# A change to a kernel

A Trainium2 kernel in raw Bass. Each change is traced through the code before it is run; then its result is given, and at the end why.

## The inputs

From the reference program:

~~~python
kernel_name = 'mk_prb_d1_jaxref_r8_eb7d6d'
~~~

The reference program's inputs, by name, type and shape:

~~~text
L0_attn_x: float32 [4, 1024, 128]
L0_attn_norm_g: float32 [128]
L0_attn_norm_b: float32 [128]
L0_attn_qw: float32 [128, 128]
L0_attn_kw: float32 [128, 128]
L0_attn_vw: float32 [128, 128]
L0_attn_ow: float32 [128, 128]
L0_attn_ob: float32 [128]
L0_attn_ffn_norm_g: float32 [128]
L0_attn_ffn_norm_b: float32 [128]
L0_attn_w1: float32 [256, 128]
L0_attn_b1: float32 [256]
L0_attn_w2: float32 [128, 256]
L0_attn_b2: float32 [128]
L0_ffn_wqkv: float32 [2, 128, 1536]
L0_ffn_q_scale: float32 [2, 64]
L0_ffn_k_scale: float32 [2, 64]
L0_ffn_wo: float32 [2, 512, 128]
L0_ffn_ln_g: float32 [2, 128]
L0_ffn_ln_b: float32 [2, 128]
L0_ffn_w1: float32 [2, 128, 682]
L0_ffn_b1: float32 [2, 682]
L0_ffn_w2: float32 [2, 341, 128]
L0_ffn_b2: float32 [2, 128]
~~~

## The kernel

This version passes the check below. Parts that the changes do not touch are left out, as marked.

~~~python
from contextlib import ExitStack
import concourse.bass as bass
import numpy as np
from concourse import mybir
F32 = mybir.dt.float32
BF16 = mybir.dt.bfloat16
ALU = mybir.AluOpType
ACT = mybir.ActivationFunctionType
AX = mybir.AxisListType
P = 128
NB = 4
T = 1024
NT = T // P
D = 128
RH, RD = 16, 8
BL = 32
NBL = P // BL
NG = 4
DEPTH = 2
H, DH = 8, 64
INNER = H * DH
WIN = 64
# ... lines 23 to 27 left out
C_ID, C_GRP, C_GQ, C_GK, C_BD, C_VM, C_CAUSAL = 0, 128, 256, 384, 512, 640, 768
C_HM = C_CAUSAL + BL
C_GM, C_SD = C_HM + NG, C_HM + 2 * NG
C_END = C_SD + 1
MASK_END = 3 * P + WIN
def constants():
# ... lines 34 to 66 left out
    before = (i[:WIN, None] <= i[None, :WIN])
# ... lines 68 to 74 left out
def need(eng, sem, value):
    if isinstance(value, int) and value <= 0:
        return
    eng.wait_ge(sem, value)
def program(nc, a, out):
    with ExitStack() as ctx:
        def sb(name, shape, dt=F32):
            return ctx.enter_context(nc.sbuf_tensor(name, shape, dt))
        def sem(name):
            return ctx.enter_context(nc.semaphore(name))
        cst = sb("cst", [P, C_END])
        ident = cst[:, C_ID:C_ID + P]
        group_avg = cst[:, C_GRP:C_GRP + P]
        causal = cst[:, C_CAUSAL:C_CAUSAL + BL]
        decay_q = cst[:, C_GQ:C_GQ + P]
        decay_k = cst[:, C_GK:C_GK + P]
        same_head = cst[:, C_BD:C_BD + P].rearrange("p (c n) -> p c n", c=NBL)
        value_mask = cst[:, C_VM:C_VM + BL].rearrange("p (h d) -> p h d", h=NG)
        place_mask = cst[:, C_HM:C_HM + NG]
        group_mask = cst[:, C_GM:C_GM + NG]
# ... lines 95 to 114 left out
        aT = sb("aT", [P, 8, P])
# ... lines 116 to 136 left out
        m1 = sb("m1", [P, 2, 2 * INNER])
# ... lines 138 to 146 left out
        prT = sb("prT", [P, H, P])
# ... lines 148 to 151 left out
        lmv = sb("lmv", [P, NB, 2])
        lbst = sb("lbst", [P, NB, 6])
        lvar = sb("lvar", [P, NB])
        lrs = sb("lrs", [P, NB])
        hn = sb("hn", [P, NB, D])
        hs = hn
# ... lines 158 to 160 left out
        xa = sb("xa", [P, NB, P])
        asq = sb("asq", [P, P])
        ass = sb("ass", [P, 2, 2])
        ars = sb("ars", [P, 2, 2])
        aqk = sb("aqk", [P, 2, 2, P])
        avm = sb("avm", [P, 2, NBL, P])
        aqkT = sb("aqkT", [P, 2, 2, P])
        araw = pr[:, :, :, :].rearrange("p u h n -> p (u h) n")[:, 0:8, :]
# ... lines 169 to 176 stand in the diff
        value_weights = aT[:, 2, :].rearrange("p (g h d) -> p g h d", g=NG, h=NG)
# ... lines 178 to 194 stand in the diff
        memset_done, mask_done = sem("memset_done"), sem("mask_done")
        xn_act, shift_done = sem("xn_act"), sem("shift_done")
        xst_done, st_done, var_done, rstd_done, xn_done, xnt_mm, xnt_ev, cs_done = (
# ... lines 198 to 200 left out
        gn = [{n: sem(f"gn{k}_{n}") for n in ("agg", "dve", "mm", "var", "rs", "done")} for k in range(2)]
        LS = {n: sem(n) for n in (
            "qk_mm", "v_mm", "sq_done", "ss_done", "mul_done", "max_ss", "rn_done", "add_done",
            "qkn_done", "t_mm", "t_ev", "v_ev", "s_mm", "mx_done", "sub_done", "exp_done",
            "pt_mm", "pt_ev", "o_mm", "rec_done", "o_done", "ot_mm", "ot_ev", "wo_mm", "xr_carried", "xr_done", "hs",
            "ln_mm", "ln_bst", "ln_st", "ln_eps", "ln_rs", "hn_done", "hnt_mm", "hnt_ev", "ag_mm", "gelu_done",
            "hf_done", "w2_mm", "x2_done")}
        h_ld = [sem(f"h_ld{b}") for b in range(NB)]
        v_top = [sem(f"v_top{b}") for b in range(NB)]
# ... lines 210 to 216 stand in the diff
        out_steps = out.rearrange("b (t p) d -> t p b d", p=P)
        block = ctx.enter_context(nc.Block())
        def need_apart(eng, sem, value):
            if isinstance(value, int):
                return need(eng, sem, value)
            register = eng.to_reg(value)
            eng.wait_ge(cst_ld, 32)
            eng.wait_ge(sem, register)
        def counted(eng, value):
            return value if isinstance(value, int) else eng.to_reg(value)
        def step_count(step):
            return NT * step[0] + step[1]
        def count(step, b):
            return NB * step_count(step) + b
# ... lines 231 to 236 left out
        def is_start(step):
            return step[0] == 0 and is_first(step)
# ... lines 239 to 256 left out
        def sp_shift(sp, step, b):
            src = xnT if step[0] == 0 else x2T
            for rows, back in ((slice(0, 64), 0), (slice(64, P), 1)):
                col0 = step[1] * P + 1 - back
# ... lines 261 to 314 left out
        def pool_slot(eng, new, old, ff, k):
# ... lines 316 to 322 left out
            if k == 0 and ff and ff[0] == 1:
                need_apart(eng, S["hs"], 2 * step_count(ff) + 2)
                if old:
# ... lines 326 to 334 stand in the diff
            block = block_tile(ff) if k == 2 else None
            if block is not None:
                for j in range(2):
                    eng.wait_ge(G["decayed"], 2 * block + j + 1)
                    eng.tensor_scalar(gg[:, j, :], gg[:, j, :], 1.0, 1.0, ALU.add, ALU.mult).then_inc(G["floor"], 1)
            if new:
                n = count(new, k)
# ... lines 342 to 344 left out
            if block is not None:
                for j in range(2):
                    eng.wait_ge(G["inverse"], 2 * block + j + 1)
                    eng.tensor_tensor(afh[:, j, :], afh[:, j, :], gg[:, j, :], ALU.mult).then_inc(G["silu"], 1)
        def pool_norm(eng, n, k):
            S = LS
            need_apart(eng, S["ss_done"], n + 1)
            eng.tensor_scalar(rn[:, k % 2, :], ss[:, k % 2, :], 1e-24, None, ALU.max).then_inc(S["max_ss"], 1)
            eng.wait_ge(S["max_ss"], n + 1)
            eng.tensor_tensor(rn[:, k % 2, :], rn[:, k % 2, :], half_neg[:, 0:2 * H], ALU.pow).then_inc(S["rn_done"], 1)
        def pool_ln(eng, step):
            S, ct = LS, step_count(step)
            need_apart(eng, S["ln_st"], NB * ct + NB)
            eng.tensor_scalar(lvar[:, :], lmv[:, :, 1], EPS, None, ALU.add).then_inc(S["ln_eps"], 1)
            eng.wait_ge(S["ln_eps"], ct + 1)
            eng.tensor_tensor(lrs[:, :], lvar[:, :], half_neg[:, 0:NB], ALU.pow).then_inc(S["ln_rs"], 1)
        def pool_add(eng, n, k):
            S = LS
            eng.wait_ge(S["mul_done"], 2 * n + 2)
            eng.tensor_tensor(m1[:, k % 2, :], m1[:, k % 2, :], m2[:, :], ALU.add).then_inc(S["add_done"], 1)
        def pool_scale(eng, n, k):
            S = LS
            eng.wait_ge(S["add_done"], n + 1)
            eng.wait_ge(S["rn_done"], n + 1)
            need(eng, S["t_mm"], 2 * (n - 1))
            eng.tensor_tensor(qkn[:, k % 2, :].rearrange("p (h d) -> p h d", d=DH),
                              m1[:, k % 2, :].rearrange("p (h d) -> p h d", d=DH),
                              rn[:, k % 2, :].unsqueeze(2).broadcast_to([P, 2 * H, DH]),
                              ALU.mult).then_inc(S["qkn_done"], 1)
        def pool_retention_norm(eng, t, b):
            n = 4 * t + b
            need_apart(eng, A["sqq"], 2 * n + 2)
            eng.tensor_scalar(ars[:, b % 2, :], ass[:, b % 2, :], 1e-24, None, ALU.max).then_inc(A["floor"], 1)
            eng.wait_ge(A["floor"], n + 1)
            eng.tensor_tensor(ars[:, b % 2, :], ars[:, b % 2, :], half_neg[:, 0:2], ALU.pow).then_inc(A["rs"], 1)
# ... lines 380 to 392 stand in the diff
            pool_state(eng, t)
        def pool_state(eng, t):
            eng.wait_ge(A["y_mm"], 4 * t + 4)
            eng.tensor_tensor(state[:, :, :], state[:, :, :], state_decay.unsqueeze(2).broadcast_to([P, NB, BL]),
# ... lines 397 to 403 stand in the diff
            need(eng, A["st_mm"], n - 1)
# ... lines 405 to 414 stand in the diff
            eng.tensor_tensor(grs[:, :], gtmp[:, 0, :], half_neg[:, 0:NB], ALU.pow).then_inc(g["rs"], 1)
        @block.gpsimd
        def _(eng):
            eng.memset(half_neg[:, :], -0.5).then_inc(memset_done, 1)
            eng.memset(state[:, :, :], 0.0).then_inc(memset_done, 1)
            eng.memset(avm[:, :, :, :], 0.0).then_inc(memset_done, 1)
            eng.memset(vx[:, :, :, :], 0.0).then_inc(memset_done, 1)
# ... lines 422 to 440 left out
            def rotary_table(l, g):
                eng.tensor_tensor(rope[l][:, :, g, :], tab[:, :, g, :],
                                  gain[l][:, g, :].unsqueeze(1).broadcast_to([P, NT, DH]),
                                  ALU.mult).then_inc(rope_done, 1)
                for s in range(2):
                    eng.tensor_tensor(rope[l][:, :, 2 + g, 32 * s:32 * s + 32], tab[:, :, 2 + g, 32 * s:32 * s + 32],
                                      gain[l][:, g, 32 - 32 * s:64 - 32 * s].unsqueeze(1).broadcast_to([P, NT, 32]),
                                      ALU.mult).then_inc(rope_done, 1)
# ... lines 449 to 463 left out
            place = (ACT.Gelu, ACT.Exp).index(function)
            eng.activation(warm[:, place:place + 1], half_neg[:, 0:1], function)
        def act_slot(eng, new, old, ff, k):
# ... lines 467 to 476 stand in the diff
                eng.wait_ge(S["t_mm"], 2 * m + 1)
                if not is_start(step):
                    eng.wait_ge(k_kept[b], 16 * step_count(step))
                eng.activation(kT[b][:, :, 0:P], pT[:, 512:1024].rearrange("p (c n) -> p c n", c=4), ACT.Copy).then_inc(S["t_ev"], 1)
                eng.wait_ge(S["t_mm"], 2 * m + 2)
                eng.activation(qT[:, :, :], pT[:, 0:512].rearrange("p (c n) -> p c n", c=4), ACT.Copy).then_inc(S["t_ev"], 1)
            if new:
                eng.wait_ge(S["v_mm"], n + 1)
                if not is_start(new):
                    eng.wait_ge(v_kept[k], 16 * step_count(new))
                eng.activation(vown[k][:, :, 0:DH], pV[:, :].rearrange("p (h d) -> p h d", h=H), ACT.Copy).then_inc(S["v_ev"], 1)
            weighted = at(new, old, k - 3)
            if weighted:
                eng.wait_ge(S["pt_mm"], weighted[2] + 1)
                eng.activation(prT[:, :, :], pT[:, :].rearrange("p (h n) -> p h n", h=H), ACT.Copy).then_inc(S["pt_ev"], 1)
            if k > 0:
                act_output(eng, old, k)
# ... lines 494 to 501 stand in the diff
                act_load_table(eng, ACT.Gelu)
                if ff[0] == 1:
                    eng.wait_ge(G["silu"], 2 * ff[1] + 2)
                act_gelu(eng, ff, 0)
            if new:
                eng.wait_ge(S["qk_mm"], n + 1)
                need(eng, S["ss_done"], n)
                eng.activation(sq[:, :], pQK[:, :], ACT.Square).then_inc(S["sq_done"], 1)
            if k == 0:
# ... lines 511 to 514 left out
                    act_gelu(eng, ff, 2)
                if ff and old:
# ... lines 517 to 533 stand in the diff
        def act_shift_residual(eng, step):
            S = LS
            eng.wait_ge(S["xr_done"], count(step, NB - 1) + 1)
            need(eng, S["hnt_mm"], step_count(step))
            eng.activation(hs[0:64, :, :], xr[0:64, :, 1:1 + P], ACT.Copy).then_inc(S["hs"], 1)
            eng.activation(hs[64:P, :, :], xr[64:P, :, 0:P], ACT.Copy).then_inc(S["hs"], 1)
        def act_exp(eng, b, n):
            eng.wait_ge(LS["sub_done"], n + 1)
            eng.activation(pr[:, b % 2, :, :], pr[:, b % 2, :, :], ACT.Exp).then_inc(LS["exp_done"], 1)
        def act_output(eng, step, b):
            if step:
                eng.wait_ge(LS["ot_mm"], count(step, b) + 1)
                bank = pV if b == 0 else pM
                eng.activation(oT[:, :, :], bank[:, :].rearrange("p (c n) -> p c n", c=4), ACT.Copy).then_inc(LS["ot_ev"], 1)
        def act_gelu(eng, step, k):
            S, l, ct, m = LS, step[0], step_count(step), CHUNKS[k][1]
            eng.wait_ge(S["ag_mm"], NC * ct + k + 1)
            if k >= 2:
# ... lines 552 to 596 stand in the diff
            for b in range(NB):
                eng.activation(xa[:, b, :], x1T[:, b, bass.ds(t * P, P)], ACT.Identity, bias=gsh[1][:, b:b + 1],
                               scale=gsc[1][:, b:b + 1]).then_inc(G["xa"], 1)
        def act_block_decay(eng, step, t):
            eng.wait_ge(LS["hf_done"], NC * step_count(step) + NC)
# ... lines 602 to 605 left out
        def _(eng):
# ... lines 607 to 621 left out
            for g, n in enumerate(("q_scale", "k_scale")):
                for l in range(DEPTH):
                    eng.dma_start(gain[l][:, g, :], a["L0_ffn_" + n][l:l + 1, :].broadcast_to([P, DH])).then_inc(gain_ld, 16)
# ... lines 625 to 630 left out
            for g in range(2):
                eng.wait_ge(awt_mm, g + 1)
                eng.activation(aT[:, 4 * g:4 * g + 4, :], pT[:, 512 * g:512 * g + 512].rearrange("p (k n) -> p k n", k=4),
                               ACT.Copy).then_inc(awt_ev, 1)
# ... lines 635 to 659 left out
        def dve_rotate(eng, step, k, weighted, ff=None, normed=None):
            S, (l, t), n = LS, step, count(step, k)
            qk = pQK[:, :].rearrange("p (g h d) -> p g h d", g=2, h=H)
# ... lines 663 to 665 left out
            def turn(m, src, by, shape, **sizes):
                eng.tensor_tensor(m.rearrange(shape, g=2, h=H, **sizes), src, by, ALU.mult).then_inc(S["mul_done"], 1)
            def turn_cos():
                need(eng, S["add_done"], n - 1)
                need(eng, S["qkn_done"], n - 1)
                turn(m1[:, k % 2, :], qk, cos, "p (g h d) -> p g h d", d=DH)
            def turn_sin():
                need(eng, S["add_done"], n)
                turn(m2[:, :], rot, sin, "p (g h s d) -> p g h s d", s=2, d=32)
            def sum_squares():
                need(eng, S["max_ss"], n - 1)
# ... lines 677 to 691 stand in the diff
                dve_hidden(eng, ff, 0)
            eng.wait_ge(S["sq_done"], n + 1)
# ... lines 694 to 696 left out
            if k == NB - 1 and l == 1 and normed:
                dve_ln(eng, normed)
            turn_cos()
# ... lines 700 to 705 stand in the diff
            sc = pS[:, :].rearrange("p (h n) -> p h n", h=H)
            eng.tensor_reduce(mx[:, :], sc, AX.X, ALU.max).then_inc(S["mx_done"], 1)
            eng.wait_ge(S["mx_done"], n + 1)
            eng.tensor_tensor(pr[:, b % 2, :, :], sc, mx[:, :].unsqueeze(2).broadcast_to([P, H, P]),
                              ALU.subtract).then_inc(S["sub_done"], 1)
        def dve_output(eng, n):
# ... lines 712 to 716 left out
            eng.tensor_tensor(o[:, :].rearrange("p (c g d) -> p g c d", g=2, d=DH), po[:, :, :, 0:DH],
                              rec[:, :, :].unsqueeze(3).broadcast_to([P, 2, 4, DH]), ALU.mult).then_inc(S["o_done"], 1)
        def dve_residual(eng, step, b):
# ... lines 720 to 722 left out
            if not is_start(step):
                eng.wait_ge(S["xr_carried"], step_count(step))
            eng.tensor_tensor(xr[:, b, 1:1 + P], (pV if b == 0 else pM)[:, 0:P], src[:, b, bass.ds(t * P + 1, P)],
                              ALU.add).then_inc(S["xr_done"], 1)
        def dve_slot(eng, new, old, ff, k):
            retain = k == NB - 1 and new and new[0] == 0
# ... lines 729 to 755 left out
            if k == 0 and old:
                if ff:
                    eng.wait_ge(LS["x2_done"], step_count(ff) + 1)
# ... lines 759 to 765 left out
        def dve_block_linear(eng, t):
            for j in range(2):
                eng.wait_ge(G["w1_mm"], 2 * t + j + 1)
                eng.tensor_scalar(afh[:, j, :], pQK[:, j * 512:(j + 1) * 512], c("b1a", j), None,
                                  ALU.add).then_inc(G["linear"], 1)
        def dve_block_inverse(eng, t):
            for j in range(2):
                eng.wait_ge(G["floor"], 2 * t + j + 1)
                eng.reciprocal(gg[:, j, :], gg[:, j, :]).then_inc(G["inverse"], 1)
        def dve_ln(eng, step):
# ... lines 776 to 782 stand in the diff
        def dve_ln_apply(eng, step):
# ... lines 784 to 790 stand in the diff
            m, pag = CHUNKS[k][1], ffn_banks[k]
            eng.wait_ge(S["gelu_done"], NC * ct + k + 1)
            eng.scalar_tensor_tensor(out=hf[0:m, k, :], in0=pag[0:m, 0:512], scalar=b1e[0:m, l, 0, k:k + 1],
                                     in1=gg[0:m, k % 2, :], op0=ALU.add, op1=ALU.mult).then_inc(S["hf_done"], 1)
        def dve_ffn_out(eng, step):
            S, (l, t), ct = LS, step, step_count(step)
            eng.wait_ge(S["w2_mm"], ct + 1)
            if l == 1:
                eng.wait_ge(G["blend"], t + 1)
            dst = x2T[:, :, bass.ds(t * P + 1, P)] if l == 0 else fin[:, :, :]
# ... lines 801 to 838 stand in the diff
                                     scalar=c("ob"), in1=xnT[:, :, bass.ds(t * P + 1, P)], op0=ALU.add,
                                     op1=ALU.add).then_inc(A["x1"], 1)
            eng.wait_ge(A["x1"], t + 1)
            for b in range(NB):
                eng.bn_stats(cbst[1][:, b, t, :], x1T[:, b, bass.ds(t * P, P)]).then_inc(A["cs"], 1)
# ... lines 844 to 852 left out
        def group_step(eng, k, value, ins):
            ins.then_inc(gn[k]["dve"], 1)
            eng.wait_ge(gn[k]["dve"], value)
        def dve_group_stats(eng, k):
            for b in range(NB):
                eng.bn_aggr(cmv[:, b, :], cbst[k][:, b, :, :]).then_inc(gn[k]["agg"], 1)
            eng.wait_ge(gn[k]["agg"], NB)
# ... lines 860 to 869 left out
        def dve_group_scale(eng, k, gain_col, bias_col):
            g = gn[k]
            eng.wait_ge(g["rs"], 1)
            group_step(eng, k, 7, eng.tensor_scalar(gsc[k][:, :], grs[:, :], gain_col, None, ALU.mult))
            group_step(eng, k, 8, eng.tensor_tensor(gtmp[:, 1, :], gst[:, 0, :], gsc[k][:, :], ALU.mult))
            eng.tensor_scalar(gsh[k][:, :], gtmp[:, 1, :], -1.0, bias_col, ALU.mult, ALU.add).then_inc(g["done"], 1)
# ... lines 876 to 962 left out
        def pe_scores(eng, step, b, n):
# ... lines 964 to 979 left out
            for j in range(4):
                for g in range(2):
                    r = slice(64 * g, 64 * g + 64)
                    col0 = g * 512 + j * P
# ... lines 984 to 1000 left out
        def pe_values(eng, b, n, turned):
# ... lines 1002 to 1008 left out
            for i in range(H):
                g, j = i // 4, i % 4
                for w in range(2):
                    col0 = g * 512 + j * (DH + 1)
                    mm = eng.matmul(pS[64 * w:64 * w + 64, col0:col0 + DH + 1], prT[:, i, 64 * w:64 * w + 64],
                                    (vown if w else vmix)[b][:, 2 * j + g, :], start=(j == 0), stop=True,
                                    skip_group_check=True)
            mm.then_inc(S["o_mm"], 1)
        def pe_turn_output(eng, n, bank=pM):
            S = LS
            eng.wait_ge(S["o_done"], n + 1)
# ... lines 1020 to 1023 left out
        def pe_wo(eng, l, n, bank=pM):
# ... lines 1025 to 1028 left out
        def pe_slot(eng, new, old, ff, k):
# ... lines 1030 to 1038 left out
            if new:
                l, n = new[0], count(new, k)
                eng.wait_ge(h_ld[k], 32 * step_count(new) + 32)
                need(eng, S["v_ev"], n)
                if k == 1 and old:
# ... lines 1044 to 1049 stand in the diff
                eng.wait_ge(G["xa"], 4 * block + 4)
                for j in range(2):
                    eng.matmul(pQK[:, j * 512:(j + 1) * 512], aT[:, 4 + j, :], xa[:, :, :], start=True,
# ... lines 1053 to 1057 left out
            if k == 0 and ff:
                ct = step_count(ff)
                eng.wait_ge(S["hn_done"], NB * ct + NB)
                for b in range(NB):
                    mm = eng.transpose(pM[:, b * P:(b + 1) * P], hn[:, b, :], ident)
                mm.then_inc(S["hnt_mm"], 1)
            if k > 0 and old:
                if k == 1 and ff:
                    eng.wait_ge(S["x2_done"], step_count(ff) + 1)
# ... lines 1067 to 1074 stand in the diff
            if new:
                need(eng, S["mul_done"], 2 * n)
                if block is not None:
                    eng.wait_ge(G["linear"], 2 * block + 2)
                for g in range(2):
                    mm = eng.matmul(pQK[:, g * 512:(g + 1) * 512], hT[:, k, :], wqkv[:, l, g * 512:(g + 1) * 512],
                                    start=True, stop=True)
# ... lines 1082 to 1088 stand in the diff
                if old:
                    if new:
                        eng.wait_ge(S["v_ev"], n + 1)
                    pe_turn_output(eng, count(old, 0), pV)
# ... lines 1093 to 1103 left out
            if k == 1 and block_ffn:
                eng.wait_ge(S["x2_done"], NT + ff[1] + 1)
                if old:
                    eng.wait_ge(S["xr_done"], count(old, 1) + 1)
                for b in range(NB):
                    mm = eng.transpose(pM[:, b * P:(b + 1) * P], fin[:, b, :], ident)
                mm.then_inc(G["fin_mm"], 1)
            if k == NB - 1 and old and not (new and new[0] == 0):
                pe_ln(eng, old)
        def pe_ln(eng, step):
# ... lines 1114 to 1120 stand in the diff
            for k in chunks:
                lo, m = CHUNKS[k]
                if k == 0:
                    eng.wait_ge(S["hnt_ev"], ct + 1)
                    if weighted:
                        eng.wait_ge(S["pt_ev"], weighted[2] + 1)
# ... lines 1127 to 1134 left out
        def pe_block_out(eng, t):
            eng.wait_ge(G["silu"], 2 * t + 2)
            for j in range(2):
                eng.matmul(pM[:, :], aT[:, 6 + j, :], afh[:, j, :], start=(j == 0), stop=False)
        def pe_ffn_out(eng, step, other):
            S, l, ct = LS, step[0], step_count(step)
            for k, (lo, m) in enumerate(CHUNKS):
                if k == NC - 1:
                    other()
                eng.wait_ge(S["hf_done"], NC * ct + k + 1)
# ... lines 1145 to 1229 stand in the diff
        def pe_group_norm(eng, k):
            eng.wait_ge(gn[k]["dve"], 3)
            eng.matmul((pM, pV)[k][:, 0:2 * NB], group_avg, cst2[:, :, :], start=True, stop=True).then_inc(gn[k]["mm"], 1)
# ... lines 1233 to 1293 left out
~~~

## The check

Each version is built for the chip and then run in the instruction-level simulator with its race detector on. The run must end, and the outputs must be finite and agree with the reference within bounds. A version can fail by a data race, a semaphore race, a deadlock, NaN or inf, wrong values, a read of memory that it has not written, or a refusal by the build. The simulator fills memory that was never written with NaN and refuses most reads of bytes that still belong to an earlier tile.

## Change 1, to the kernel above

~~~diff
--- before.py
+++ after.py
@@ -169,8 +169,7 @@
         state = sb("state", [P, NB, BL])
         vx = sb("vx", [P, 2, NBL, P])
         kx = hidden[:, 0:2 * INNER].rearrange("p (u c j n) -> p u c j n", u=2, c=NBL, j=NG)
-        qx = prT[:, :, :].rearrange("p h n -> p (h n)").rearrange("p (u c g n) -> p u c g n", u=2, c=NBL, g=NG)
-        sm = m1[:, 0, :].rearrange("p (u c g n) -> p u c g n", u=2, c=NBL, g=NG)
+        sm = m1[:, 0, :].rearrange("p (u g c n) -> p u g c n", u=2, c=NBL, g=NG)
         before = sb("before", [P, NB, NBL, BL])
         ayT = gg[:, 0, :]
         afh = avm[:, :, :, :].rearrange("p u c n -> p u (c n)")
@@ -178,17 +177,17 @@
         fin = aqk[:, :, :, :].rearrange("p u g n -> p (u g) n")
         xs = sb("xs", [P, NB, D])
         osb = aqkT[:, :, :, :].rearrange("p u g n -> p (u g) n")
-        pQK = ctx.enter_context(nc.psum_tensor("pQK", [P, 1024], F32))
+        pQS = ctx.enter_context(nc.psum_tensor("pQS", [P, 2048], F32))
+        pQK, pS = pQS[:, 0:1024], pQS[:, 1024:2048]
         pV = ctx.enter_context(nc.psum_tensor("pV", [P, 512], F32))
         pT = ctx.enter_context(nc.psum_tensor("pT", [P, 1024], F32))
-        pS = ctx.enter_context(nc.psum_tensor("pS", [P, 1024], F32))
         pM = ctx.enter_context(nc.psum_tensor("pM", [P, 512], F32))
         ffn_banks = (pT, pS, pT)
         xn_banks = (pM, pV)
-        qkv_banks = (pV[:, :], pT[:, 512:1024])
-        pY = pS[:, 512:1024]
-        def score_bank(b):
-            return pQK[:, 512 * (b % 2):512 * (b % 2) + 512]
+        head_scores = pQS[:, :].rearrange("p (g n) -> p g n", g=NG)[:, :, 0:P].rearrange("p g (c n) -> p g c n", c=NBL)
+        pKV = pT[:, 768:768 + P]
+        def ln_bank(step):
+            return pV if step[0] == 0 and step[1] + 1 < NT else pM
         x_ld = [[sem(f"x_ld{h}_{b}") for b in range(NB)] for h in range(2)]
         cst_ld, tab_ld, aw_ld, wqkv_ld, w1_ld, w_ld, gain_ld, col_ld = (
             sem(n) for n in ("cst_ld", "tab_ld", "aw_ld", "wqkv_ld", "w1_ld", "w_ld", "gain_ld", "col_ld"))
@@ -210,7 +209,7 @@
         v_kept = [sem(f"v_kept{b}") for b in range(NB)]
         k_kept = [sem(f"k_kept{b}") for b in range(NB)]
         A = {n: sem(f"a_{n}") for n in (
-            "xa", "qkv_mm", "sqq", "v", "floor", "rs", "qk", "t_mm", "t_ev", "vx_mm", "vx", "kx", "qx", "st_mm", "sm",
+            "xa", "qkv_mm", "raw", "sqq", "v", "floor", "rs", "qk", "t_mm", "t_ev", "vx_mm", "vx", "kx", "st_mm", "sm",
             "kv_mm", "kvm", "y_mm", "yt", "faded", "state", "ow_mm", "x1", "cs")}
         G = {n: sem(f"g_{n}") for n in ("xa", "w1_mm", "linear", "decayed", "floor", "inverse", "silu", "blend", "fin_mm", "xs", "osb", "out")}
         x_steps = a["L0_attn_x"].rearrange("b (t p) d -> t p b d", p=P)
@@ -326,9 +325,16 @@
                     eng.wait_ge(S["xr_carried"], step_count(old))
                 eng.tensor_tensor(xr[:, :, 1:1 + P], xr[:, :, 1:1 + P], x1T[:, :, bass.ds(ff[1] * P, P)],
                                   ALU.add).then_inc(G["blend"], 1)
-            retain = k == NB - 1 and new and new[0] == 0
-            if retain:
+            if k == 2 and new and new[0] == 0:
+                n = count(new, k)
+                pool_norm(eng, n, k)
                 pool_retention_norm(eng, new[1], 0)
+                pool_add(eng, n, k)
+                return
+            if k == NB - 1 and new and new[0] == 0:
+                pool_retention_norm(eng, new[1], 1)
+                pool_place_keys(eng, new[1], 0)
+                pool_scale(eng, count(new, 2), 2)
                 return
             if old and k == NB - 1:
                 pool_ln(eng, old)
@@ -380,13 +386,13 @@
         def pool_retention(eng, t, old):
             last = NB - 1
             n = count((0, t), last)
-            pool_retention_norm(eng, t, 1)
-            for b in range(NB):
-                pool_mask_qk(eng, t, b)
-                if b + 2 < NB:
-                    pool_retention_norm(eng, t, b + 2)
+            pool_place_keys(eng, t, 1)
+            pool_retention_norm(eng, t, 2)
+            pool_retention_norm(eng, t, 3)
+            pool_place_keys(eng, t, 2)
             if old:
                 pool_ln(eng, old)
+            pool_place_keys(eng, t, 3)
             pool_norm(eng, n, last)
             pool_add(eng, n, last)
             pool_scale(eng, n, last)
@@ -397,7 +403,7 @@
                               ALU.mult).then_inc(A["faded"], 1)
             eng.wait_ge(A["faded"], t + 1)
             eng.tensor_tensor(state[:, :, :], state[:, :, :], before[:, :, NBL - 1, :], ALU.add).then_inc(A["state"], 1)
-        def pool_mask_qk(eng, t, b):
+        def pool_place_keys(eng, t, b):
             n = 4 * t + b
             shape = [P, NBL, NG, BL]
             eng.wait_ge(A["t_ev"], n + 1)
@@ -405,10 +411,6 @@
             eng.tensor_tensor(kx[:, b % 2, :, :, :],
                               aqkT[:, b % 2, 1, :].rearrange("p (c n) -> p c n", c=NBL).unsqueeze(2).broadcast_to(shape),
                               place_mask.unsqueeze(1).unsqueeze(3).broadcast_to(shape), ALU.mult).then_inc(A["kx"], 1)
-            need(eng, A["y_mm"], n - 1)
-            eng.tensor_tensor(qx[:, b % 2, :, :, :],
-                              aqkT[:, b % 2, 0, :].rearrange("p (c n) -> p c n", c=NBL).unsqueeze(2).broadcast_to(shape),
-                              group_mask.unsqueeze(1).unsqueeze(3).broadcast_to(shape), ALU.mult).then_inc(A["qx"], 1)
         def pool_group_norm(eng, k):
             g = gn[k]
             eng.wait_ge(g["var"], 1)
@@ -467,10 +469,7 @@
             S = LS
             if new:
                 n = count(new, k)
-            if k == NB - 1 and new and new[0] == 0:
-                if is_start(new):
-                    eng.wait_ge(gn[0]["done"], 1)
-                act_retention_in(eng, new[1])
+            retained = new[1] if new and new[0] == 0 else None
             turned = at(new, old, k - 2)
             if turned:
                 step, b, m = turned
@@ -494,8 +493,11 @@
             if ff and k == 0:
                 eng.wait_ge(S["hnt_mm"], step_count(ff) + 1)
                 eng.activation(hnT[:, :], pM[:, :], ACT.Copy).then_inc(S["hnt_ev"], 1)
-            if k == NB - 1 and new and new[0] == 0:
-                act_retention_project(eng, new[1], 0)
+            if k == 2 and retained == 0:
+                eng.wait_ge(gn[0]["done"], 1)
+                act_retention_in(eng, 0)
+            if k >= 2 and retained is not None:
+                act_retention_keep(eng, retained, k - 2)
             if k == 0 and turned:
                 act_exp(eng, b, m)
             if k == 0 and ff:
@@ -517,17 +519,17 @@
                     act_load_table(eng, ACT.Exp)
                 if block_tile(ff) is not None:
                     act_block_in(eng, block_tile(ff))
-            if k == NB - 1 and new and new[0] == 0:
-                act_retention_project(eng, new[1], 1)
-            else:
+            if k < NB - 1 or retained is None:
                 if old and k == NB - 1:
                     act_shift_residual(eng, old)
                 if k > 0 and turned:
                     act_exp(eng, b, m)
+            if k == 1 and retained:
+                act_retention_in(eng, retained)
             if k == 1 and block_tile(ff) is not None:
                 act_block_decay(eng, ff, block_tile(ff))
         def act_retention_in(eng, t):
-            need_apart(eng, A["vx_mm"], 4 * t)
+            need_apart(eng, A["qkv_mm"], 4 * t)
             for b in range(NB):
                 eng.activation(xa[:, b, :], xnT[:, b, bass.ds(t * P + 1, P)], ACT.Identity, bias=gsh[0][:, b:b + 1],
                                scale=gsc[0][:, b:b + 1]).then_inc(A["xa"], 1)
@@ -552,45 +554,45 @@
                 eng.wait_ge(S["hf_done"], NC * ct + k - 1)
             eng.activation(gg[0:m, k % 2, :], ffn_banks[k][0:m, 512:1024], ACT.Gelu,
                            bias=b1e[0:m, l, 1, k:k + 1]).then_inc(S["gelu_done"], 1)
-        def act_retention_project(eng, t, b):
+        def act_retention_keep(eng, t, b):
             n = 4 * t + b
-            bank = qkv_banks[b % 2]
             eng.wait_ge(A["qkv_mm"], n + 1)
-            need(eng, A["rs"], n - 1)
-            for g in range(2):
-                need(eng, A["sqq"], 2 * n + g)
-                eng.activation(asq[:, :], bank[:, g * P:(g + 1) * P], ACT.Square,
-                               accum_out=ass[:, b % 2, g:g + 1]).then_inc(A["sqq"], 1)
             need(eng, A["kv_mm"], n - 1)
+            eng.activation(aqk[:, b % 2, :, :], pV[:, 0:2 * P].rearrange("p (g n) -> p g n", g=2),
+                           ACT.Copy).then_inc(A["raw"], 1)
             for c_ in range(NBL):
                 rows = slice(0, (c_ + 1) * BL)
-                copied = eng.activation(avm[rows, b % 2, c_, :], bank[rows, 2 * P:3 * P], ACT.Copy)
+                copied = eng.activation(avm[rows, b % 2, c_, :], pV[rows, 2 * P:3 * P], ACT.Copy)
             copied.then_inc(A["v"], 1)
+        def act_retention_turned(eng, t, b):
+            eng.wait_ge(A["t_mm"], 4 * t + b + 1)
+            eng.activation(aqkT[:, b % 2, :, :], pT[:, 512:768].rearrange("p (g n) -> p g n", g=2),
+                           ACT.Copy).then_inc(A["t_ev"], 1)
         def act_place_values(eng, t, b):
             n = 4 * t + b
-            eng.wait_ge(A["vx_mm"], n + 1)
+            eng.wait_ge(A["vx_mm"], t + 1)
             need(eng, A["y_mm"], n - 1)
             for j in range(NG):
                 rows = slice(BL * j, BL * j + BL)
                 placed = eng.activation(vx[rows, b % 2, :, :].rearrange("p c (g h d) -> p (c g) h d", g=NG, h=NG)[:, :, j, :],
-                                        pT[rows, 0:P].rearrange("p (m d) -> p m d", d=RD), ACT.Copy)
+                                        pT[rows, b * P:(b + 1) * P].rearrange("p (m d) -> p m d", d=RD), ACT.Copy)
             placed.then_inc(A["vx"], 1)
         def act_retention(eng, t, old):
-            for k in range(NB):
-                n = 4 * t + k
-                eng.wait_ge(A["t_mm"], n + 1)
-                need(eng, A["qx"], n - 1)
-                eng.activation(aqkT[:, k % 2, :, :], pM[:, 0:256].rearrange("p (g n) -> p g n", g=2),
-                               ACT.Copy).then_inc(A["t_ev"], 1)
-                if k == 0:
-                    act_exp(eng, 1, count((0, t), 1))
-                act_place_values(eng, t, k)
-                if k + 2 < NB:
-                    act_retention_project(eng, t, k + 2)
-                if k == 0 and old:
-                    act_shift_residual(eng, old)
+            act_retention_turned(eng, t, 0)
+            act_place_values(eng, t, 0)
+            act_retention_turned(eng, t, 1)
+            act_retention_keep(eng, t, 2)
+            if old:
+                act_shift_residual(eng, old)
+            act_place_values(eng, t, 1)
+            act_retention_keep(eng, t, 3)
+            act_exp(eng, 1, count((0, t), 1))
+            act_retention_turned(eng, t, 2)
+            act_place_values(eng, t, 2)
+            act_retention_turned(eng, t, 3)
+            act_place_values(eng, t, 3)
             eng.wait_ge(A["y_mm"], 4 * t + 4)
-            eng.activation(ayT, pY, ACT.Copy).then_inc(A["yt"], 1)
+            eng.activation(ayT, pM[:, :], ACT.Copy).then_inc(A["yt"], 1)
         def act_block_in(eng, t):
             eng.wait_ge(gn[1]["done"], 1)
             need(eng, G["w1_mm"], 2 * t)
@@ -677,15 +679,17 @@
                 eng.tensor_reduce(ss[:, k % 2, :], sq[:, :].rearrange("p (h d) -> p h d", d=DH), AX.X,
                                   ALU.add).then_inc(S["ss_done"], 1)
             if k == NB - 1 and l == 0:
-                dve_retention_qk(eng, t, 0)
+                dve_retention_scale(eng, t, 0)
+                dve_retention_squares(eng, t, 1)
+                eng.wait_ge(S["sq_done"], n + 1)
+                turn_cos()
                 if normed:
                     dve_residual(eng, normed, k)
-                eng.wait_ge(S["sq_done"], n + 1)
-                turn_cos()
+                turn_sin()
+                dve_retention_scale(eng, t, 1)
                 if weighted:
                     dve_output(eng, weighted[2])
-                dve_retention_qk(eng, t, 1)
-                turn_sin()
+                dve_block_sums(eng, t, 0)
                 sum_squares()
                 return
             if ff:
@@ -700,6 +704,8 @@
             if ff:
                 dve_hidden(eng, ff, 1)
             turn_sin()
+            if k == 2 and l == 0:
+                dve_retention_squares(eng, t, 0)
         def dve_scores(eng, b, n):
             S = LS
             eng.wait_ge(S["s_mm"], n + 1)
@@ -776,7 +782,7 @@
             S, ct = LS, step_count(step)
             eng.wait_ge(S["ln_mm"], ct + 1)
             for b in range(NB):
-                eng.bn_stats(lbst[:, b, :], pM[:, b * D:(b + 1) * D]).then_inc(S["ln_bst"], 1)
+                eng.bn_stats(lbst[:, b, :], ln_bank(step)[:, b * D:(b + 1) * D]).then_inc(S["ln_bst"], 1)
             need_apart(eng, S["ln_bst"], NB * ct + NB)
             for b in range(NB):
                 eng.bn_aggr(lmv[:, b, :], lbst[:, b, :]).then_inc(S["ln_st"], 1)
@@ -784,7 +790,7 @@
             S, ct = LS, step_count(step)
             eng.wait_ge(S["ln_rs"], ct + 1)
             for b in range(NB):
-                eng.tensor_scalar(hn[:, b, :], pM[:, b * D:(b + 1) * D], lmv[:, b, 0:1], lrs[:, b:b + 1],
+                eng.tensor_scalar(hn[:, b, :], ln_bank(step)[:, b * D:(b + 1) * D], lmv[:, b, 0:1], lrs[:, b:b + 1],
                                   ALU.subtract, ALU.mult).then_inc(S["hn_done"], 1)
         def dve_hidden(eng, step, k):
             S, l, ct = LS, step[0], step_count(step)
@@ -801,38 +807,49 @@
             bias = c("b2") if l == 0 else c("b2sum")
             eng.scalar_tensor_tensor(out=dst, in0=pM[:, :].rearrange("p (b n) -> p b n", b=NB), scalar=bias,
                                      in1=xr[:, :, 1:1 + P], op0=ALU.add, op1=ALU.add).then_inc(S["x2_done"], 1)
-        def dve_retention_qk(eng, t, b):
+        def dve_retention_squares(eng, t, b):
             n = 4 * t + b
-            eng.wait_ge(A["rs"], n + 1)
-            eng.wait_ge(A["v"], n + 1)
-            need(eng, A["kv_mm"], n - 1)
+            eng.wait_ge(A["raw"], n + 1)
+            need(eng, A["floor"], n - 1)
+            for g in range(2):
+                need(eng, A["sqq"], 2 * n + g)
+                eng.scalar_tensor_tensor(out=asq[:, :], in0=aqk[:, b % 2, g, :], scalar=1.0, in1=aqk[:, b % 2, g, :],
+                                         op0=ALU.mult, op1=ALU.mult, accum_out=ass[:, b % 2, g:g + 1]).then_inc(A["sqq"], 1)
+        def dve_retention_scale(eng, t, b):
+            eng.wait_ge(A["rs"], 4 * t + b + 1)
             for g, dec in enumerate((decay_q, decay_k)):
-                eng.scalar_tensor_tensor(out=aqk[:, b % 2, g, :], in0=qkv_banks[b % 2][:, g * P:(g + 1) * P],
-                                         scalar=ars[:, b % 2, g:g + 1], in1=dec, op0=ALU.mult,
-                                         op1=ALU.mult).then_inc(A["qk"], 1)
-        def dve_retention(eng, t, old):
-            eng.wait_ge(LS["qkn_done"], 4 * t + 3)
-            for k in range(NB + 1):
-                if k > 0:
-                    dve_block_scores(eng, t, k - 1)
-                if k < NB:
-                    n = 4 * t + k
-                    eng.wait_ge(A["kv_mm"], n + 1)
-                    need(eng, A["state"], t)
-                    eng.tensor_tensor(before[:, k, :, :], pS[:, 0:P].rearrange("p (c n) -> p c n", c=NBL),
-                                      same_head, ALU.mult).then_inc(A["kvm"], 1)
-                if k + 2 < NB:
-                    dve_retention_qk(eng, t, k + 2)
-                if k == NB - 1 and old:
-                    dve_ln(eng, old)
+                eng.scalar_tensor_tensor(out=aqk[:, b % 2, g, :], in0=aqk[:, b % 2, g, :], scalar=ars[:, b % 2, g:g + 1],
+                                         in1=dec, op0=ALU.mult, op1=ALU.mult).then_inc(A["qk"], 1)
+        def dve_block_sums(eng, t, b):
+            n = 4 * t + b
+            eng.wait_ge(A["kv_mm"], n + 1)
+            eng.wait_ge(A["t_ev"], n + 1)
+            need(eng, A["state"], t)
+            eng.tensor_tensor(before[:, b, :, :], pKV.rearrange("p (c n) -> p c n", c=NBL), same_head,
+                              ALU.mult).then_inc(A["kvm"], 1)
         def dve_block_scores(eng, t, b):
             n = 4 * t + b
             eng.wait_ge(A["st_mm"], n + 1)
             need(eng, A["y_mm"], n - 1)
-            eng.tensor_tensor(sm[:, b % 2, :, :, :],
-                              score_bank(b).rearrange("p (c g n) -> p c g n", c=NBL, g=NG),
-                              causal.unsqueeze(1).unsqueeze(1).broadcast_to([P, NBL, NG, BL]),
+            if b == 0:
+                eng.wait_ge(LS["qkn_done"], 4 * t + 3)
+            eng.tensor_tensor(sm[:, b % 2, :, :, :], head_scores,
+                              causal.unsqueeze(1).unsqueeze(1).broadcast_to([P, NG, NBL, BL]),
                               ALU.mult).then_inc(A["sm"], 1)
+        def dve_retention(eng, t, old):
+            dve_retention_squares(eng, t, 2)
+            dve_block_sums(eng, t, 1)
+            dve_block_scores(eng, t, 0)
+            dve_retention_scale(eng, t, 2)
+            dve_retention_squares(eng, t, 3)
+            dve_block_scores(eng, t, 1)
+            dve_retention_scale(eng, t, 3)
+            dve_block_sums(eng, t, 2)
+            if old:
+                dve_ln(eng, old)
+            dve_block_scores(eng, t, 2)
+            dve_block_sums(eng, t, 3)
+            dve_block_scores(eng, t, 3)
         def dve_retention_out(eng, t):
             eng.wait_ge(A["ow_mm"], t + 1)
             eng.scalar_tensor_tensor(out=x1T[:, :, bass.ds(t * P, P)], in0=pS[:, 0:512].rearrange("p (b n) -> p b n", b=NB),
@@ -1044,6 +1061,10 @@
                     eng.wait_ge(S["xr_done"], count(old, 0) + 1)
                 if new == (1, 0) and k == NB - 1:
                     eng.wait_ge(gn[1]["dve"], 4)
+                if k == 0 and ff and ln_bank(ff) is pV:
+                    eng.wait_ge(S["hn_done"], NB * step_count(ff) + NB)
+                if k == NB - 1 and l == 0:
+                    eng.wait_ge(A["v"], 4 * new[1] + 1)
                 eng.matmul(pV[:, :], hT[:, k, :], wqkv[:, l, 1024:1536], start=True, stop=True).then_inc(S["v_mm"], 1)
             if block is not None:
                 need(eng, S["mul_done"], 2 * n if new else 0)
@@ -1067,8 +1088,9 @@
                 if k == 2 and block_ffn:
                     eng.wait_ge(G["osb"], ff[1] + 1)
                 pe_turn_output(eng, count(old, k))
-            if k == NB - 1 and new and new[0] == 0:
-                pe_retention_project(eng, new[1], 0)
+            if k >= 2 and new and new[0] == 0:
+                eng.wait_ge(S["v_ev"], n + 1)
+                pe_retention_project(eng, new[1], k - 2)
             if new == (1, 0) and k == 2:
                 eng.wait_ge(S["v_ev"], n + 1)
                 pe_group_norm(eng, 1)
@@ -1082,7 +1104,8 @@
                 mm.then_inc(S["qk_mm"], 1)
             if k == NB - 1 and new and new[0] == 0:
                 eng.wait_ge(S["pt_ev"], 4 * new[1] + 1)
-                pe_retention_project(eng, new[1], 1)
+                pe_block_values(eng, new[1])
+                pe_retention_turn(eng, new[1], 0)
             if k == 0:
                 if ff:
                     pe_hidden(eng, ff, (0, 1), turned, weighted)
@@ -1114,7 +1137,7 @@
             S = LS
             eng.wait_ge(S["hs"], 2 * step_count(step) + 2)
             for b in range(NB):
-                mm = eng.transpose(pM[:, b * P:(b + 1) * P], hs[:, b, :], ident)
+                mm = eng.transpose(ln_bank(step)[:, b * P:(b + 1) * P], hs[:, b, :], ident)
             mm.then_inc(S["ln_mm"], 1)
         def pe_hidden(eng, step, chunks, turned, weighted):
             S, l, ct = LS, step[0], step_count(step)
@@ -1145,85 +1168,88 @@
                 mm = eng.matmul(pM[:, :], w2[0:m, l, k, :], hf[0:m, k, :], start=(k == 0 and l == 0), stop=(k == NC - 1))
             mm.then_inc(S["w2_mm"], 1)
         def pe_retention_project(eng, t, b):
+            eng.wait_ge(A["xa"], 4 * t + b + 1)
+            need(eng, A["v"], 4 * t + b)
+            eng.matmul(pV[:, 0:3 * P], xa[:, b, :], aT[:, 0:3, :], start=True, stop=True).then_inc(A["qkv_mm"], 1)
+        def pe_retention_turn(eng, t, b):
+            n = 4 * t + b
+            eng.wait_ge(A["qk"], 2 * n + 2)
+            need(eng, A["kvm"], n)
+            for g in range(2):
+                mm = eng.transpose(pT[:, 512 + g * P:512 + (g + 1) * P], aqk[:, b % 2, g, :], ident)
+            mm.then_inc(A["t_mm"], 1)
+            eng.wait_ge(A["v"], n + 1)
+            for g in range(NG):
+                cols = slice(BL * g, BL * g + BL)
+                mm = eng.matmul(pKV[cols, :].rearrange("p (c n) -> p c n", c=NBL), aqk[:, b % 2, 1, cols],
+                                avm[:, b % 2, :, cols], start=True, stop=True)
+            mm.then_inc(A["kv_mm"], 1)
+        def pe_retention(eng, t, old):
+            if old:
+                eng.wait_ge(LS["xr_done"], count(old, NB - 1) + 1)
+            pe_retention_project(eng, t, 2)
+            pe_retention_turn(eng, t, 1)
+            pe_block_scores(eng, t, 0)
+            pe_block_history(eng, t, 0)
+            pe_retention_project(eng, t, 3)
+            pe_block_output(eng, t, 0)
+            pe_block_scores(eng, t, 1)
+            pe_retention_turn(eng, t, 2)
+            pe_block_history(eng, t, 1)
+            pe_block_output(eng, t, 1)
+            if old:
+                eng.wait_ge(A["v"], 4 * t + 4)
+                pe_ln(eng, old)
+            pe_block_scores(eng, t, 2)
+            pe_retention_turn(eng, t, 3)
+            pe_block_history(eng, t, 2)
+            pe_block_output(eng, t, 2)
+            pe_block_scores(eng, t, 3)
+            pe_block_history(eng, t, 3)
+            pe_block_output(eng, t, 3)
+        def pe_block_values(eng, t):
+            for b in range(NB):
+                for c_ in range(NBL):
+                    for j in range(NG):
+                        col0 = b * P + c_ * BL
+                        mm = eng.matmul(pT[BL * j:BL * j + BL, col0:col0 + BL], xa[:, b, c_ * BL:(c_ + 1) * BL],
+                                        value_weights[:, :, j, :], start=True, stop=True)
+            mm.then_inc(A["vx_mm"], 1)
+        def pe_block_scores(eng, t, b):
             n = 4 * t + b
             if b == 0:
-                eng.wait_ge(A["xa"], 4 * t + 4)
-                eng.wait_ge(LS["v_ev"], 4 * t + 4)
-            need(eng, A["qk"], 2 * (n - 1))
-            eng.matmul(qkv_banks[b % 2][:, 0:3 * P], xa[:, b, :], aT[:, 0:3, :], start=True,
-                       stop=True).then_inc(A["qkv_mm"], 1)
-        def pe_retention(eng, t, old):
-            eng.wait_ge(LS["pt_ev"], 4 * t + 1)
-            if old:
-                eng.wait_ge(LS["xr_done"], count(old, NB - 1) + 1)
-            for k in range(NB + 1):
-                if k < NB:
-                    n = 4 * t + k
-                    eng.wait_ge(A["qk"], 2 * n + 2)
-                    need(eng, A["t_ev"], n)
-                    for g in range(2):
-                        mm = eng.transpose(pM[:, g * P:(g + 1) * P], aqk[:, k % 2, g, :], ident)
-                    mm.then_inc(A["t_mm"], 1)
-                if k > 0:
-                    pe_block_scores(eng, t, k - 1)
-                if k + 2 < NB:
-                    pe_retention_project(eng, t, k + 2)
-                if k == NB - 1 and old:
-                    eng.wait_ge(A["t_ev"], 4 * t + 4)
-                    pe_ln(eng, old)
-                if k < NB:
-                    pe_block_values(eng, t, k)
-                    pe_block_sums(eng, t, k)
-                if k > 0:
-                    pe_block_output(eng, t, k - 1)
-        def pe_block_values(eng, t, b):
-            need(eng, A["vx"], 4 * t + b)
+                eng.wait_ge(LS["mul_done"], 8 * t + 8)
+                eng.wait_ge(LS["o_done"], 4 * t + 1)
+            eng.wait_ge(A["kx"], n + 1)
+            need(eng, A["sm"], n)
             for c_ in range(NBL):
-                for j in range(NG):
-                    mm = eng.matmul(pT[BL * j:BL * j + BL, c_ * BL:(c_ + 1) * BL], xa[:, b, c_ * BL:(c_ + 1) * BL],
-                                    value_weights[:, :, j, :], start=True, stop=True)
-            mm.then_inc(A["vx_mm"], 1)
-        def pe_block_sums(eng, t, b):
-            if b == 0:
-                eng.wait_ge(LS["o_done"], 4 * t + 1)
-            need(eng, A["kvm"], 4 * t + b)
-            for g in range(NG):
-                cols = slice(BL * g, BL * g + BL)
-                mm = eng.matmul(pS[cols, 0:P].rearrange("p (c n) -> p c n", c=NBL), aqk[:, b % 2, 1, cols],
-                                avm[:, b % 2, :, cols], start=True, stop=True)
-            mm.then_inc(A["kv_mm"], 1)
-        def pe_block_output(eng, t, b):
-            n = 4 * t + b
+                for g in range(NG):
+                    rows = slice(BL * g, BL * g + BL)
+                    mm = eng.matmul(head_scores[:, g, c_, :], kx[rows, b % 2, c_, :, :],
+                                    aqkT[rows, b % 2, 0, c_ * BL:(c_ + 1) * BL], start=True, stop=True)
+            mm.then_inc(A["st_mm"], 1)
+        def pe_block_history(eng, t, b):
             need(eng, A["state"], t)
             for g in range(NG):
                 rows = slice(BL * g, BL * g + BL)
-                eng.matmul(pY[rows, b * P:(b + 1) * P].rearrange("p (c n) -> p c n", c=NBL), state[:, b, :],
-                           qx[:, b % 2, :, g, :], start=True, stop=False, skip_group_check=True)
-            eng.wait_ge(A["kvm"], n + 1)
+                eng.matmul(pM[rows, b * P:(b + 1) * P], state[rows, b, :], aqkT[rows, b % 2, 0, :], start=True, stop=False,
+                           skip_group_check=True)
+            eng.wait_ge(A["kvm"], 4 * t + b + 1)
             for c_ in range(1, NBL):
                 for g in range(NG):
                     rows, col0 = slice(BL * g, BL * g + BL), b * P + c_ * BL
-                    eng.matmul(pY[rows, col0:col0 + BL], before[:, b, c_ - 1, :], qx[:, b % 2, c_, g, :], start=False,
-                               stop=False, skip_group_check=True)
+                    eng.matmul(pM[rows, col0:col0 + BL], before[rows, b, c_ - 1, :],
+                               aqkT[rows, b % 2, 0, c_ * BL:(c_ + 1) * BL], start=False, stop=False, skip_group_check=True)
+        def pe_block_output(eng, t, b):
+            n = 4 * t + b
             eng.wait_ge(A["vx"], n + 1)
             eng.wait_ge(A["sm"], n + 1)
             for c_ in range(NBL):
                 for g in range(NG):
                     rows, col0 = slice(BL * g, BL * g + BL), b * P + c_ * BL
-                    mm = eng.matmul(pY[rows, col0:col0 + BL], vx[:, b % 2, c_, rows], sm[:, b % 2, c_, g, :],
+                    mm = eng.matmul(pM[rows, col0:col0 + BL], vx[:, b % 2, c_, rows], sm[:, b % 2, g, c_, :],
                                     start=False, stop=True, skip_group_check=True)
             mm.then_inc(A["y_mm"], 1)
-        def pe_block_scores(eng, t, b):
-            n = 4 * t + b
-            if b == 0:
-                eng.wait_ge(LS["mul_done"], 8 * t + 8)
-            eng.wait_ge(A["kx"], n + 1)
-            eng.wait_ge(A["qx"], n + 1)
-            need(eng, A["sm"], n - 1)
-            for c_ in range(NBL):
-                mm = eng.matmul(score_bank(b)[:, c_ * P:(c_ + 1) * P], kx[:, b % 2, c_, :, :], qx[:, b % 2, c_, :, :],
-                                start=True, stop=True)
-            mm.then_inc(A["st_mm"], 1)
         def pe_retention_out(eng, t):
             eng.wait_ge(A["yt"], t + 1)
             eng.matmul(pS[:, 0:512], aT[:, 3, :], ayT[:, :], start=True, stop=True).then_inc(A["ow_mm"], 1)
~~~

### Trace

1. Hunks in order.
- Buffers: `qx` (alias of `prT`) goes; `sm` becomes `u g c n`.
- PSUM: `pQK`, `pS` merge into `pQS` (4 banks); `head_scores` takes 128 columns of each bank; `pKV = pT[:, 768:896]`; `ln_bank` picks `pV` or `pM`; `pY` goes.
- Semaphores: `raw` added, `qx` removed.
- Pool: norm 0 moves to slot 2; norm 1, keys 0 and `pool_scale(.., 2)` move to slot 3; `pool_retention` reordered.
- ACT: `act_retention_in` moves to slot 1 (slot 2 at t=0) and waits on `qkv_mm`; `keep` copies `pV` to `aqk`, `avm`; `turned` reads `pT[:, 512:768]`; `ayT` reads `pM`.
- DVE: squares, scale, sums, scores reordered; `need(kv_mm, n-1)` moves to ACT.
- PE: projections into `pV`; values into `pT[:, 0:512]`; scores and history take operands from partition rows `32g`; output in `pM`.

2. Space. `pQS` 4 + `pV` 1 + `pT` 2 + `pM` 1 = 8 banks, as before. SBUF does not grow.

3. Are the new operands legal? Scores: `kx[rows, ...]` is K=32, M=128 and `aqkT[rows, ...]` starts on the same partition, so the row tile is 32g with output from partition 0. History: operands and output all start at 32g, tile (32g, 32g). The Trainium skill, "TensorE: Matmul & The Clock Gate", allows tile positions at 0/32/64/96 when they match the operands' start partitions; these match. `scalar_tensor_tensor` with `accum_out` is new on DVE; both inputs are `aqk` from partition 0, and the skill describes accumulator outputs on that engine. GpSimd touches only SBUF.

4. Do row tiles collide? The Trainium skill, "PSUM — Partial Sum Buffer", quotes that different row tiles cannot use one bank at the same time, and records measured collisions for one bank and quadrant. Scores: row tile g writes bank g of `pQS`, so each has its own bank. History: four row tiles write `pM`, one bank, each in its own quadrant, with no wait between them. By the bank-wide wording this is a conflict; by the measured one it is clean. The `state` matmul and the `before` matmuls of one g share a row tile. The full-row output matmuls follow behind `wait_ge(A["sm"])`, which orders them after the scores, not after the history matmuls' completion. This stays a possible bank conflict.

5. Accumulation in `pM`. History b starts with `start=True` per quadrant, clearing the bank's bits there and writing columns 128b to 128b+127. PE order is history 0, project 3 (`pV`), output 0, scores 1, turn 2 (`pT`), history 1, output 1, `pe_ln`, and so on. Each output b comes before history b+1. For t=1 to 6 `ln_bank(old)` with old=(0,t-1) is `pV`, and t=7 has old=(0,6), 6+1<8, also `pV`. So no start lands in `pM` inside a group.

6. `pT` bank 1 holds the transposes (512:768, read by ACT) and `pKV` (768:896, read by DVE). Turn n writes both. ACT reads after `t_mm` n+1, while PE goes on: after `wait_ge(A["v"], n + 1)` the four `pKV` matmuls write the same bank on all quadrants. Is ACT's copy ordered against them? ACT: `wait_ge(A["t_mm"], 4*t+b+1)`, then reads `pT[:, 512:768]`. PE: `mm.then_inc(A["t_mm"], 1)`, `wait_ge(A["v"], n+1)`, matmuls to `pKV`. `v` n+1 comes from `keep` n, which ACT issues before `turned` n. No wait on `t_ev` or `kv_mm` lies between them. At t=0, b=0: `t_mm` reaches 1, ACT starts its read, `v`≥1 is long met, and PE writes columns 768:896 of that bank. The cited page says different addresses in one bank and quadrant still collide. The old code kept these apart: transposes in `pM`, sums in `pS`. The DVE side is guarded (`kv_mm` and `t_ev` n+1), and the next turn waits on `kvm` n, which implies `t_ev` n. The ACT read against the PE write has no ordering line.

7. One relief for step 6: ACT program order. At b=0 ACT reaches `turned` 0 only after slot 3 ends, but nothing there waits on `kv_mm` 4t+1; `keep(t,1)` needs `kv_mm` ≥ 4t only. At b=1 the previous ACT wait is `vx_mm` t+1 and `y_mm` 4t-1, neither after kv 4t+2. At b=2, `keep(t,3)` needs `kv_mm` 4t+2, short of the 4t+3 required. At b=3, `place_values` 2 needs `y_mm` 4t+1, earlier than turn 3. The pair is unordered on every trip.

8. `aqkT` reuse. The removed `need(A["qx"], n - 1)` guarded it, and PE now reads the q half directly in scores and history. `turned` n overwrites slot n%2 after `t_mm` n+1. Turn 2 is issued after scores 0, history 0 and output 0; matmuls complete in program order per the tensor page, so `t_mm` 4t+3 covers them. Turn 3 follows history 1. Pool's read for `kx` n-2 is covered because scores n-2 waited on `kx`.

9. `pV` reuse. Project n needs `v` ≥ n, the increment on the last copy of `keep` n-1; the `raw` copy precedes it in the queue. Slot 3's value matmul waits `v` 4t+1; `pe_ln` waits `v` 4t+4; slot 0 waits `hn_done`. Projects 0 and 1 wait `v_ev`; project 2 needs `v` 4t+2.

10. `aqk`, `ass`, `ars`. `keep` n waits `kv_mm` n-1, after turn n-2 read the slot. Squares need `floor` n-1 before rewriting `ass`; scale waits `rs` n+1, which follows `sqq` 2n+2. Pool's write of `ars` n follows `sqq`, behind `raw` n+1, `kv_mm` n-1 and `qk`, so scale n-2 is done.

11. `xa` and `pT` bank 0. `act_retention_in` now waits `qkv_mm` 4t; project 3 of t-1 is issued after `pe_block_values`, so the in-order completion covers it. Values write bank 0 after `pt_ev` 4t+1; the slot-3 `qT` copy precedes the `prT` copy on ACT. `vx_mm` now counts one per t, matching t+1.

12. Deadlock? Slot 3 at t=0: PE project 1, ACT keep 1, DVE scale 0 (`rs` 1 from slot 2), squares 1, pool norm 1, then keys 0 waits `t_ev` 1. That needs turn 0 (`qk` 2, `pt_ev` 1, met) and ACT finishing slot 3, whose Square needs `ss_done` 3 from slot 2. `pool_scale(.., 2)` follows; DVE scores 0 waits `qkn_done` 3, supplied by it. `turn_sin` needs `add_done` 3 from slot 2. PE scores 0 waits `mul_done` 8 and `o_done` 1, both before DVE's sums 0. No cycle appears in the printed lines; the remaining slot-2 lines are left out.

13. Weighing. Steps 6 and 7 give an unordered ACT read and PE write in `pT` bank 1 on every retention batch, first at t=0, b=0; the bytes are disjoint, so it is a bank conflict rather than an address overlap. Step 4's row tiles come later and are only possible. Counts, accumulation and buffer reuse close. The forecast is a data race by bank conflict; a pass remains possible if only overlapping bytes are compared.

Verdict before the run: it fails with a data race (chance of passing: 38 in 100).

### Result

The version failed with a data race.

~~~text
PsumBankConflict: PSUM bank conflict (core 0): Activation READ(pT) and the earlier PE WRITE(pT) both use PSUM bank 6, partitions 0-31, and nothing orders them: the earlier instruction is PE instruction #198 and engine Activation is only synchronized with PE instructions through #197.
Prior Instruction I-6547 :  PE Matmult wait:S[a_v]>=1 out=[dt.float32@pT_set+768:[[1024, 32], [1, 128]]] in=[dt.float32@avm_set:[[1024, 128], [128, 4], [1, 32]], dt.float32@aqk_set+128:[[512, 128], [1, 32]]] start_tensor_calc=True stop_tensor_calc=True tile_size=(128, 32) tile_position=(0, 0) 
Current Instruction I-1962 : ACT Activation wait:S[a_t_mm]>=1 out=[dt.float32@aqkT_set:[[512, 128], [1, 256]]] in=[dt.float32@pT_set+512:[[1024, 128], [1, 256]], 0, 1, 0] func=ActivationFunctionType.Copy  update:S[a_t_ev]++1
~~~

## Trying a fix

Steps 6 and 7 found this fault. PE #198, I-6547, is the first `pKV` matmul, writing from `pT` column 768 after `a_v` 1; ACT I-1962 reads from column 512 after `a_t_mm` 1, which covers PE only through #197. ACT must wait for `kv_mm`, raised after all writes of that turn. A PE wait on `t_ev` would also do, but would stall its queue.

~~~diff
--- before.py
+++ after.py
@@ -566,5 +566,5 @@
             copied.then_inc(A["v"], 1)
         def act_retention_turned(eng, t, b):
-            eng.wait_ge(A["t_mm"], 4 * t + b + 1)
+            eng.wait_ge(A["kv_mm"], 4 * t + b + 1)
             eng.activation(aqkT[:, b % 2, :, :], pT[:, 512:768].rearrange("p (g n) -> p g n", g=2),
                            ACT.Copy).then_inc(A["t_ev"], 1)
~~~

`kv_mm` n+1 follows both transposes and all four sums, and the next turn waits for `kvm` n, which follows `t_ev` n+1, so the read has the bank free on both sides. The added dependency is `v` n+1, and each `keep` precedes its `turned` on ACT, so no cycle arises. The `pM` row tiles of step 4 or a left-out line may still hide a second fault, but a pass is likelier. Chance of passing: 77 in 100.

The patched version passed the check.

The pass confirms the forecast; the patched version was not run on a chip. The patch cures the fault and gives up only the overlap of ACT's copy with the four `pKV` matmuls of its turn. The forecast's "the next turn waits for `kvm` n" is one low: with `t_ev` at n+1, that turn waits for `kvm` n+1. `A["t_mm"]` is still incremented, though no printed line waits on it any more.

## Why change 1 failed

The rule that decides is in the Trainium skill, "PSUM — Partial Sum Buffer": two engines may not access one bank and quadrant at once, even at disjoint columns. On a chip an overlap raises `PSUM_COLLISION`, and the colliding read mostly returns wrong data (not run), so the harm is real. Before the change the banks differed: ACT read the transposes from `pM` while PE wrote the sums to `pS`, so waiting on the transposes alone was enough.

The trace in hindsight. The forecast was right. Step 6 decided it, naming the pair at t=0, b=0; step 7's counts (`kv_mm` 4t, 4t+2, `y_mm` 4t+1) recount correctly. One line of step 1 is false: `need(eng, A["kv_mm"], n - 1)` does not move to ACT, which already had it; only the DVE copy of that wait is dropped. Step 6's remark that the next turn waits on `kvm` n, which implies `t_ev` n, is one low in both counts: that turn waits for `kvm` n+1, which follows `t_ev` n+1. Step 13's doubt, whether only overlapping bytes are compared, is settled: the check works by bank and partitions. Step 4's second suspicion, the row tiles writing `pM` in `pe_block_history`, stands unchanged in the patched version, so the check accepts it; on a chip it is not run. Step 12 rested partly on left-out slot lines, and step 3 on an unconfirmed `accum_out` form; the patched version keeps both, builds and ends.

To carry over. When a change packs a second matmul output into a PSUM bank that another engine evacuates, list the matmuls that follow the increment the reader waits on, and check whether any of them writes the same bank and quadrant, whatever its columns, without being ordered after the read.
